# A change to a kernel

A Trainium2 kernel in Tile. Each change is traced through the code before it is run; then its result is given, and at the end why.

## The inputs

From the reference program:

~~~python
kernel_name = 'mk_seq_postln_d1_jaxref_r4_21fde0'
_drawn_inputs = setup_inputs
def setup_inputs(seed: int=0):
    np.random.seed(seed)
    _w = jnp.asarray
    def _L0_attn_setup():
        import jax, jax.numpy as jnp
        import numpy as np
        D_MODEL = 512
        NUM_HEADS = 16
        HEAD_DIM = D_MODEL // NUM_HEADS
        def _rotary(x, head_dim):
            T = x.shape[-2]
            pos = jnp.arange(T, dtype=jnp.float32)[:, None]
            dim = jnp.arange(head_dim // 2, dtype=jnp.float32)[None, :]
            angle = pos * (1.0 / jnp.power(10000.0, 2.0 * dim / head_dim))
            cos = jnp.cos(angle)
            sin = jnp.sin(angle)
            x1 = x[..., :head_dim // 2]
            x2 = x[..., head_dim // 2:]
            return jnp.concatenate([x1 * cos - x2 * sin, x2 * cos + x1 * sin], axis=-1)
        key = jax.random.key(seed)
        ks = jax.random.split(key, 9)
        B, T, D, H, HD = (2, 512, D_MODEL, NUM_HEADS, HEAD_DIM)
        s = 1.0 / np.sqrt(D)
        return {'x': jax.random.normal(ks[0], (B, T, D), jnp.float32), 'Wq': jax.random.normal(ks[1], (D, D), jnp.float32) * s, 'bq': jnp.zeros((D,), jnp.float32), 'Wk': jax.random.normal(ks[2], (D, HD), jnp.float32) * s, 'bk': jnp.zeros((HD,), jnp.float32), 'Wv': jax.random.normal(ks[3], (D, HD), jnp.float32) * s, 'bv': jnp.zeros((HD,), jnp.float32), 'Wo': jax.random.normal(ks[4], (D, D), jnp.float32) * s, 'bo': jnp.zeros((D,), jnp.float32)}
    _L0_attn_in = _L0_attn_setup()
    def _L0_ffn_setup():
        import jax, jax.numpy as jnp
        import numpy as np
        EPS = 1e-08
        def _quantize(w):
            gamma = jnp.mean(jnp.abs(w))
            return jnp.clip(jnp.round(w / (gamma + EPS)), -1.0, 1.0)
        def _bitlinear(x, w):
            return jnp.matmul(x, _quantize(w).T)
        key = jax.random.key(seed)
        k1, k2, k3, k4 = jax.random.split(key, 4)
        d, h = (512, 1408)
        x = jax.random.normal(k1, (4, 512, d), dtype=jnp.float32)
        w1 = jax.random.normal(k2, (h, d), dtype=jnp.float32)
        w2 = jax.random.normal(k3, (h, d), dtype=jnp.float32)
        w3 = jax.random.normal(k4, (d, h), dtype=jnp.float32)
        return {'x': x, 'w1': w1, 'w2': w2, 'w3': w3}
    _L0_ffn_in = _L0_ffn_setup()
    _d = {'L0_attn_x': _L0_attn_in['x'], 'L0_attn_Wq': _L0_attn_in['Wq'], 'L0_attn_bq': _L0_attn_in['bq'], 'L0_attn_Wk': _L0_attn_in['Wk'], 'L0_attn_bk': _L0_attn_in['bk'], 'L0_attn_Wv': _L0_attn_in['Wv'], 'L0_attn_bv': _L0_attn_in['bv'], 'L0_attn_Wo': _L0_attn_in['Wo'], 'L0_attn_bo': _L0_attn_in['bo'], 'L0_ffn_w1': _L0_ffn_in['w1'], 'L0_ffn_w2': _L0_ffn_in['w2'], 'L0_ffn_w3': _L0_ffn_in['w3']}
    _x0 = _d['L0_attn_x']
    _d['L0_attn_x'] = jax.random.normal(jax.random.fold_in(jax.random.key(seed), 1), (4, 512, 512), dtype=_x0.dtype)
    del _x0
    return _d
def setup_inputs(seed=0):
    import zlib
    import numpy as np
    out = dict(_drawn_inputs(seed))
    spreads = {'L0_attn_bq': (0.0, 0.553),
     'L0_attn_bk': (0.0, 0.764),
     'L0_attn_bv': (0.0, 0.1),
     'L0_attn_bo': (0.0, 0.1)}
    factors = {}
    for name, (base, spread) in spreads.items():
        noise = np.random.default_rng([zlib.crc32(name.encode()), seed]).standard_normal(out[name].shape)
        drawn = base * np.exp(spread * noise) if base else spread * noise
        out[name] = jnp.asarray(drawn.astype(out[name].dtype))
    for name, factor in factors.items():
        out[name] = (out[name] * factor).astype(out[name].dtype)
    return out
~~~

## The kernel

This version passes the check below.

~~~python
from contextlib import ExitStack
import concourse.bass as bass
import concourse.tile as tile
from concourse import mybir
from concourse.bass import ts
from concourse.masks import make_identity
from concourse._compat import with_exitstack
F32 = mybir.dt.float32
F32R = mybir.dt.float32r
BF16 = mybir.dt.bfloat16
I32 = mybir.dt.int32
AF = mybir.ActivationFunctionType
ALU = mybir.AluOpType
AX = mybir.AxisListType
PSUM = bass.MemoryType.PSUM
DRAM = bass.MemoryType.DRAM
P = 128
HD = 32
HALF = HD // 2
LN_EPS = 1e-5
Q_EPS = 1e-8
@with_exitstack
def postln_block(
    ctx: ExitStack,
    tc: tile.TileContext,
    x: bass.AP,
    xT: bass.AP,
    wq: bass.AP,
    bq: bass.AP,
    wkv: bass.AP,
    bkv: bass.AP,
    wo: bass.AP,
    bo: bass.AP,
    wf: bass.AP,
    cos: bass.AP,
    sin: bass.AP,
    out: bass.AP,
):
    nc = tc.nc
    B, T, D = x.shape
    NC = D // P
    NT = T // P
    NF = wf.shape[1]
    NG = P // HD
    SCALE = 1.0 / float(HD) ** 0.5
    W = 512
    WARM = 24
    const = ctx.enter_context(tc.tile_pool(name="const", bufs=1))
    small = ctx.enter_context(tc.tile_pool(name="small", bufs=2))
    work = ctx.enter_context(tc.tile_pool(name="work", bufs=2))
    xp = ctx.enter_context(tc.tile_pool(name="xp", bufs=8))
    hp = ctx.enter_context(tc.tile_pool(name="hp", bufs=8))
    wp = ctx.enter_context(tc.tile_pool(name="wp", bufs=4))
    esp = ctx.enter_context(tc.tile_pool(name="esp", bufs=6))
    dram = ctx.enter_context(tc.tile_pool(name="dram", bufs=1, space=DRAM))
    ps_sc = ctx.enter_context(tc.tile_pool(name="ps_sc", bufs=2, space=PSUM))
    ps_acc = ctx.enter_context(tc.tile_pool(name="ps_acc", bufs=1, space=PSUM))
    ps_mm = ctx.enter_context(tc.tile_pool(name="ps_mm", bufs=2, space=PSUM))
    pin = tc.keep_in_program_order
    def mm(out, lhsT, rhs, start, stop):
        tc.keep_in_program_order(nc.tensor.matmul(out, lhsT=lhsT, rhs=rhs, start=start, stop=stop))
    def move(out, in_):
        pin(nc.sync.dma_start(out=out, in_=in_))
    def transpose(out, in_, identity):
        tc.keep_in_program_order(nc.tensor.transpose(out, in_, identity))
    ident = const.tile([P, P], F32, name="ident")
    make_identity(nc, ident)
    ones = const.tile([P, P], F32, name="ones")
    nc.gpsimd.memset(ones, 1.0)
    ones_r = const.tile([P, P], F32R, name="ones_r")
    nc.gpsimd.memset(ones_r.bitcast(F32), 1.0)
    one_i = const.tile([P, NT], I32, name="one_i")
    nc.gpsimd.memset(one_i, 1)
    wkv_sb = const.tile([P, NC, P], F32, name="wkv_sb")
    wq_sb = const.tile([P, NC, NC, P], F32, name="wq_sb")
    wo_sb = const.tile([P, NC, D], F32, name="wo_sb")
    bq_sb = const.tile([P, NC], F32, name="bq_sb")
    bkv_sb = const.tile([P, 1], F32, name="bkv_sb")
    bo_sb = const.tile([P, D], F32, name="bo_sb")
    cos_sb = const.tile([P, T], F32, name="cos_sb")
    sin_sb = const.tile([P, T], F32, name="sin_sb")
    class Batch:
        def __init__(self):
            self.transposed = -1
            self.negm, self.mx, self.ctxT, self.qT, self.xT = {}, {}, {}, [], []
    batches = [Batch() for _ in range(B)]
    chunks = iter([(b, c) for b in range(B) for c in range(NC)])
    def load_xT(n):
        for _ in range(n):
            b, c = next(chunks, (None, None))
            if b is not None:
                batches[b].xT.append(work.tile([P, T], F32, tag="xT", name="xT", bufs=6))
                move(batches[b].xT[c], xT[b, :, c, :])
    move(wkv_sb, wkv)
    load_xT(NC)
    move(wq_sb[:, 0], wq[:, 0])
    move(bkv_sb, bkv)
    move(bq_sb, bq)
    move(cos_sb, cos)
    move(sin_sb, sin)
    for c in range(1, NC):
        move(wq_sb[:, c], wq[:, c])
    load_xT(2)
    warm = ps_mm.tile([P, P], F32, tag="mm", name="warm")
    for _ in range(WARM):
        mm(warm, ones, ones, True, True)
    kept = [[dram.tile([P, W], F32R, name=f"w{m}_{f}") for f in range(NF)] for m in range(3)]
    def quantized():
        order = ((0, False), (1, False), (0, True), (2, False), (1, True), (2, True))
        jobs = [(m, last, f) for m, last in order for f in range(NF)]
        raws, part, hi = {}, {}, {}
        def load(k):
            if k < len(jobs):
                m, _, f = jobs[k]
                raws[k] = wp.tile([P, W], F32, tag="wd", name="raw", bufs=5)
                nc.gpsimd.dma_start(out=raws[k], in_=wf[m, f])
        AHEAD = 3
        for k in range(AHEAD):
            load(k)
        for k, (m, last, f) in enumerate(jobs):
            load(k + AHEAD)
            raw = raws.pop(k)
            if not last:
                if f == 0:
                    part[m] = small.tile([P, NF], F32, tag="part", name="part", bufs=3)
                junk = work.tile([P, W], BF16, tag="th", name="junk")
                pin(nc.scalar.activation(junk, raw, AF.Abs, accum_out=part[m][:, f : f + 1]))
            else:
                if f == 0:
                    row = small.tile([P, 1], F32, tag="row", name="row")
                    nc.vector.tensor_reduce(row, part[m], AX.X, ALU.add)
                    pg = ps_mm.tile([P, 1], F32, tag="mm", name="pg")
                    mm(pg, ones, row, True, True)
                    gamma = small.tile([P, 1], F32, tag="gamma", name="gamma")
                    nc.vector.tensor_scalar(gamma, pg, 1.0 / (NF * W * P), Q_EPS, ALU.mult, ALU.add)
                    hi[m] = small.tile([P, 1], F32, tag="hi", name="hi")
                    nc.vector.tensor_scalar(hi[m], gamma, 0.5, None, ALU.mult)
                sgn = work.tile([P, W], BF16, tag="th", name="sgn")
                pin(nc.scalar.activation(sgn, raw, AF.Sign, bias=hi[m]))
                q = wp.tile([P, W], F32R, tag="wg", name="q")
                pin(nc.vector.scalar_tensor_tensor(q, raw, hi[m], sgn, ALU.is_gt, ALU.min))
                nc.gpsimd.dma_start(out=kept[m][f].bitcast(F32), in_=q.bitcast(F32))
            yield
    swap = [(i + HALF) % HD for i in range(HD)]
    def rotated(outs, src, bias, r, n, pool):
        w = work.tile([P, T], F32, tag="rot_b", name="w")
        a = work.tile([P, T], F32, tag="rot_c", name="a", bufs=1)
        if pool:
            nc.gpsimd.tensor_tensor(a[0:n], r[0:n], cos_sb[0:n], ALU.mult)
        else:
            nc.vector.scalar_tensor_tensor(a[0:n], src[0:n], bias[0:n], cos_sb[0:n], ALU.add, ALU.mult)
        nc.vector.stream_shuffle(w[0:n], r[0:n], swap)
        nc.vector.tensor_tensor(w[0:n], w[0:n], sin_sb[0:n], ALU.mult)
        for out, rows in outs:
            nc.vector.tensor_tensor(out, a[rows], w[rows], ALU.add)
    def project_in(b):
        s = batches[b]
        n = P - HD
        pk = ps_mm.tile([P, T], F32, tag="mm", name="pk")
        for c in range(NC):
            mm(pk, wkv_sb[:, c, :], s.xT[c], c == 0, c == NC - 1)
            if c == 1:
                yield -1.8
        kv = work.tile([P, T], F32, tag="rot_a", name="kv")
        nc.scalar.activation(kv, pk, AF.Identity, bias=bkv_sb)
        s.kT = work.tile([P, T], F32, tag="kT", name="kT", bufs=3)
        rotated(
            [(s.kT[0:n], slice(0, n)), (s.kT[n:P], slice(0, HD))], pk, bkv_sb, kv, n, b == 0
        )
        yield 1.8
        s.qT = []
        for c in range(NC):
            while 2 * NC + 2 <= b * NC + c and now - NT * (b * NC + c - 2 * NC - 2) < NT:
                yield 0
            pq = ps_mm.tile([P, T], F32, tag="mm", name="pq")
            for d in range(NC):
                mm(pq, wq_sb[:, c, d, :], s.xT[d], d == 0, d == NC - 1)
                if d == 1:
                    yield -1.8
            r = work.tile([P, T], F32, tag="rot_a", name="r")
            nc.scalar.activation(r, pq, AF.Identity, bias=bq_sb[:, c : c + 1])
            s.qT.append(work.tile([P, T], F32, tag="qT", name="qT", bufs=10))
            rotated(
                [(s.qT[c], slice(0, P))], pq, bq_sb[:, c : c + 1], r, P, b == 0
            )
            if c == 0:
                pv = ps_mm.tile([P, NT, HD], F32, tag="mm", name="pv")
                for t in range(NT):
                    transpose(pv[:, t, :], kv[n:P, ts(t, P)], ident[n:P, n:P])
                s.v = work.tile([P, NT, HD], F32, tag="v", name="v", bufs=3)
                nc.scalar.copy(s.v, pv)
            yield 1.8
        load_xT(NC)
    def maxima(b, c, t):
        s = batches[b]
        if t == 0:
            s.mx[c] = small.tile([P, NG, NT], F32, tag="mx", name="mx")
        for j in range(2):
            ps = ps_sc.tile([P, 2, T], F32, tag="sc", name="ps")
            for i in range(2):
                rows = ts(2 * j + i, HD)
                mm(ps[:, i, :], s.qT[c][rows, ts(t, P)], s.kT[rows, :], True, True)
            with tc.high_priority():
                nc.vector.tensor_reduce(s.mx[c][:, 2 * j : 2 * j + 2, t], ps, AX.X, ALU.max)
    def spread(b, c):
        s = batches[b]
        pm = ps_mm.tile([NG * NT, P], F32, tag="mm", name="pm")
        transpose(pm, s.mx[c].rearrange("p i t -> p (i t)"), ident)
        m = small.tile([NG * NT, 2, P], F32R, tag="m", name="m")
        mH, mL = m[:, 0, :], m[:, 1, :]
        nc.scalar.mul(mH, pm, -1.0)
        nc.vector.scalar_tensor_tensor(mL, pm, -1.0, mH.bitcast(F32), ALU.mult, ALU.subtract)
        s.negm[c] = work.tile([P, T], F32R, tag="negm", name="negm", bufs=3)
        yield
        rows = dram.tile([2, NG, T], F32, tag="rows", name="rows", bufs=3)
        move(rows.rearrange("n i (t k) -> (i t) n k", k=P), m.bitcast(F32))
        yield
        for n in range(2):
            move(s.negm[c].bitcast(F32).rearrange("(i r) k -> i r k", r=HD)[:, n], rows[n])
        yield
    def scores(b, c, t):
        s = batches[b]
        pss = []
        for j in range(2):
            ps = ps_sc.tile([P, 2, T], F32, tag="sc", name="ps")
            pss.append(ps)
            for i in range(2):
                rows = ts(2 * j + i, HD)
                mm(ps[:, i, :], s.kT[rows, ts(t, P)], s.qT[c][rows, :], True, False)
        for j, ps in enumerate(pss):
            for i in range(2):
                rows = slice(HD * (2 * j + i), HD * (2 * j + i) + 2)
                mm(ps[:, i, :], ones_r[rows, :], s.negm[c][rows, :], False, True)
        es = []
        for j, ps in enumerate(pss):
            e = esp.tile([P, 2, T], F32, tag="es", name="es")
            with tc.high_priority():
                nc.scalar.activation(e, ps, AF.Exp, scale=SCALE)
            es.append(e)
        if b > 0:
            if t == 0:
                s.first = es
            elif t == 1:
                s.total = [work.tile([P, 2, T], F32, tag=f"total{j}", name="total", bufs=1) for j in range(2)]
                for j in range(2):
                    nc.gpsimd.tensor_tensor(s.total[j], s.first[j], es[j], ALU.add)
            else:
                for j in range(2):
                    nc.gpsimd.tensor_tensor(s.total[j], s.total[j], es[j], ALU.add)
        return es
    def columns(out, left, right, start, stop):
        for i in range(NG):
            mm(out[ts(i, HD), :], left, right[i // 2][:, i % 2, :], start, stop)
    def weigh(b, c, t, es):
        s = batches[b]
        if t == 0:
            s.acc = ps_acc.tile([P, T], F32, tag="acc", name="acc")
            s.ctxT[c] = work.tile([P, T], F32, tag="ctxT", name="ctxT", bufs=6)
        columns(s.acc, s.v[:, t, :], es, t == 0, t == NT - 1)
        if b == 0:
            if t == 0:
                s.den = ps_acc.tile([P, T], F32, tag="den", name="den")
            columns(s.den, ones[:, 0:HD], es, t == 0, t == NT - 1)
        if t == NT - 1:
            nc.scalar.copy(s.ctxT[c], s.acc)
    def normalize(b, c):
        s = batches[b]
        if b > 0:
            s.den = ps_acc.tile([P, T], F32, tag="den", name="den")
            columns(s.den, ones[:, 0:HD], s.total, True, True)
        sums = work.tile([P, T], F32, tag="sums", name="sums", bufs=1)
        nc.scalar.copy(sums, s.den)
        yield
        flat = [dram.tile([NG, T], F32, tag=f"flat{i}", name="flat", bufs=3) for i in range(2)]
        move(flat[0], sums.rearrange("(i r) k -> i r k", r=HD)[:, 0])
        yield
        few = small.tile([P, NG * T // P], F32, tag="few", name="few")
        move(few, flat[0].rearrange("i (r j) -> (i r) j", r=HD))
        yield
        pin(nc.vector.reciprocal(few, few))
        move(flat[1].rearrange("i (r j) -> (i r) j", r=HD), few)
        yield
        rden = work.tile([P, T], F32, tag="rden", name="rden", bufs=1)
        for i in range(NG):
            move(rden[ts(i, HD), :], flat[1][i].partition_broadcast(HD))
        yield
        pin(nc.gpsimd.tensor_tensor(s.ctxT[c], s.ctxT[c], rden, ALU.mult))
        yield
    def layernorm(hs, mv):
        n = len(hs)
        v, y, a, shift = (
            small.tile([P, NT], F32, tag=f"ln{k}", name="ln")[:, 0:n] for k in range(4)
        )
        half = small.tile([P, NT], I32, tag="half", name="half")[:, 0:n]
        nc.vector.tensor_scalar(v, mv[:, :, 1], LN_EPS, None, ALU.add)
        nc.vector.tensor_tensor(half, v.bitcast(I32), one_i[:, 0:n], ALU.logical_shift_right)
        nc.vector.tensor_scalar(y.bitcast(I32), half, -1.0, float(0x5F3759DF), ALU.mult, ALU.add)
        for _ in range(3):
            nc.vector.tensor_tensor(a, y, y, ALU.mult)
            nc.vector.scalar_tensor_tensor(a, a, -0.5, v, ALU.mult, ALU.mult)
            nc.vector.scalar_tensor_tensor(y, a, 1.5, y, ALU.add, ALU.mult)
        nc.vector.scalar_tensor_tensor(shift, mv[:, :, 0], -1.0, y, ALU.mult, ALU.mult)
        for t, h in enumerate(hs):
            nc.scalar.activation(h, h, AF.Identity, bias=shift[:, t : t + 1], scale=y[:, t : t + 1])
    def stats(h, mv, t):
        st = small.tile([P, 6], F32, tag="st", name="st", bufs=4)
        nc.vector.bn_stats(st, h)
        nc.vector.bn_aggr(mv[:, t, :], st)
    def load_x(b):
        batches[b].x = []
        for t in range(NT):
            xt = xp.tile([P, D], F32, tag="x", name="xt")
            move(xt, x[b, ts(t, P), :])
            nc.gpsimd.tensor_tensor(xt, xt, bo_sb, ALU.add)
            batches[b].x.append(xt)
        yield
    def split(head, tail, whole):
        nc.scalar.copy(head, whole)
        nc.vector.tensor_tensor(tail, whole, head.bitcast(F32), ALU.subtract)
    def load_weight(m, f):
        tag, bufs = ("wd", 5) if m == 2 else ("wg", 4)
        w = wp.tile([P, W], F32R, tag=tag, name=tag, bufs=bufs)
        move(w.bitcast(F32), kept[m][f].bitcast(F32))
        return w
    def project_out(b):
        s = batches[b]
        s.transposed = 0
        mv = small.tile([P, NT, 2], F32, tag="mv", name="mv")
        for t in range(NT):
            po = ps_mm.tile([P, D], F32, tag="mm", name="po")
            for c in range(NC):
                mm(po, s.ctxT[c][:, ts(t, P)], wo_sb[:, c, :], c == 0, c == NC - 1)
                if c == 1:
                    yield -1.8
            nc.vector.tensor_tensor(s.x[t], s.x[t], po, ALU.add)
            stats(s.x[t], mv, t)
            if t == NT - 1:
                layernorm(s.x, mv)
                ready = slot + 3
            yield 1.8
        while slot < ready or (b and not batches[b - 1].y_done):
            yield 0
        s.y = [work.tile([P, NC, T], F32R, tag=f"y{i}", name=f"y{i}", bufs=1) for i in range(2)]
        s.y_done = False
        for t in range(NT):
            pt = ps_mm.tile([P, NC, P], F32, tag="mm", name="pt")
            for c in range(NC):
                transpose(pt[:, c, :], s.x[t][:, ts(c, P)], ident)
            split(s.y[0][:, :, ts(t, P)], s.y[1][:, :, ts(t, P)], pt)
            s.transposed = t + 1
            yield 0.9
        s.w = [load_weight(m, 0) for m in range(2)] + [load_weight(0, 1)]
        fill.add(feed_forward(b))
    def feed_forward(b):
        s = batches[b]
        mv = small.tile([P, NT, 2], F32, tag="mv2", name="mv2")
        after = [(m, f) for f in range(NF) for m in range(2)][3:]
        parts = [range(f, min(f + 4, NF)) for f in range(0, NF, 4)]
        w3 = [[] for _ in parts]
        th = {}
        def product(k, m):
            w = s.w.pop(0).rearrange("p (c m) -> p c m", c=NC)
            if after:
                s.w.append(load_weight(*after.pop(0)))
            if len(w3[k]) < len(parts[k]):
                w3[k].append(load_weight(2, parts[k][len(w3[k])]))
            g = ps_mm.tile([P, T], F32, tag="mm", name="gu")
            for c in range(NC):
                for i, part in enumerate(s.y):
                    mm(g, w[:, c, :], part[:, c, :], c == 0 and i == 0, c == NC - 1 and i == 1)
            return g
        def gate(k, f):
            th[f] = work.tile([P, T], F32, tag="th", name="th")
            nc.scalar.activation(th[f], product(k, 0), AF.Tanh, scale=0.5)
        for k, fs in enumerate(parts):
            h = []
            for f in fs:
                if f not in th:
                    gate(k, f)
                    yield 1.9
                up = product(k, 1)
                hw = work.tile([P, T], F32, tag="hw", name="hw")
                nc.vector.scalar_tensor_tensor(hw, th[f], 1.0, up, ALU.add, ALU.mult)
                h.append([hp.tile([P, T], F32R, tag="h", name=f"h{i}") for i in range(2)])
                split(*h[-1], hw)
                s.y_done = f == NF - 1
                yield 1.9
            if fs[-1] + 1 < NF:
                gate(k + 1, fs[-1] + 1)
                yield 1.9
            for t in range(NT):
                while fs[-1] + 1 == NF and b + 1 < B and 0 <= batches[b + 1].transposed <= t:
                    yield 0
                po = ps_mm.tile([P, D], F32, tag="mm", name="po")
                for n, w in enumerate(w3[k]):
                    for i in range(2):
                        mm(
                            po,
                            h[n][i][:, ts(t, P)],
                            w,
                            n == 0 and i == 0,
                            n == len(fs) - 1 and i == 1,
                        )
                nc.vector.scalar_tensor_tensor(s.x[t], po, 0.5, s.x[t], ALU.mult, ALU.add)
                if fs[-1] + 1 == NF:
                    stats(s.x[t], mv, t)
                    if b + 1 == B:
                        layernorm(s.x[t : t + 1], mv[:, t : t + 1, :])
                        late.append((slot + 1, store(b, t)))
                    elif t == NT - 1:
                        layernorm(s.x, mv)
                yield 0.24 * 2 * len(fs)
        if b + 1 < B:
            for t in range(NT):
                late.append((slot + 2, store(b, t)))
    def store(b, t):
        move(out[b, ts(t, P), :], batches[b].x[t])
        yield
    class Fill:
        def __init__(self):
            self.gens, self.urgent, self.due, self.turn, self.open = [], [], 0.0, True, None
        def add(self, gen):
            self.gens.append(gen)
        def next_of(self, gens):
            while gens:
                length = next(gens[0], None)
                if length is not None:
                    self.open = gens if length < 0 else None
                    return abs(length)
                gens.pop(0)
            return None
        def one(self):
            if self.open is not None:
                return self.next_of(self.open)
            kinds = (self.urgent, self.gens) if self.turn else (self.gens, self.urgent)
            for gens in kinds:
                length = self.next_of(gens)
                if length:
                    self.turn = gens is self.gens
                    return length
            return 0
        def draw(self, us):
            self.due += us
            least = us > 0
            while least or self.due > 0.9:
                least = False
                length = self.one()
                if not length:
                    self.due = 0.0
                    break
                self.due -= length
    fill = Fill()
    weights = quantized()
    def quantize(n):
        for _ in range(n):
            next(weights, None)
    steps = [(b, c, t) for b in range(B) for c in range(NC) for t in range(NT)]
    LEAD = 6
    PER = NC * NT
    late = []
    slot = 0
    now = -1
    def next_slot(us):
        nonlocal slot
        slot += 1
        fill.draw(us)
        for entry in list(late):
            if slot >= entry[0] and next(entry[1], "end") == "end":
                late.remove(entry)
    def find_maxima(n):
        if n >= len(steps):
            return
        b, c, t = steps[n]
        while len(batches[b].qT) <= c:
            fill.one()
        maxima(b, c, t)
        if t == NT - 1:
            late.append((slot + (1 if now < 0 else 2), spread(b, c)))
    def feed(b):
        fill.urgent.append(project_out(b))
        yield
    fill.add(project_in(0))
    while not batches[0].qT:
        fill.one()
    for b in range(1, B):
        fill.add(project_in(b))
    for n in range(LEAD):
        find_maxima(n)
        quantize(2)
        next_slot(3.0)
        if n == 0:
            move(wo_sb, wo.rearrange("(c p) m -> p c m", p=P))
            move(bo_sb, bo.partition_broadcast(P))
    last = None
    for n, (b, c, t) in enumerate(steps):
        now = n
        pace = (1.8, 4.0, 4.8, 4.6)[b]
        es = scores(b, c, t)
        if last is not None:
            weigh(*last)
        last = (b, c, t, es)
        if t == NT - 1:
            begin = slot + (4 if b else 3)
            late.append((begin, normalize(b, c)))
            if c == NC - 1:
                late.append((begin + 6, feed(b)))
                late.append((slot + 4, load_x(b)))
        next_slot(0.4 * pace if b else 0)
        find_maxima(n + LEAD)
        quantize(4)
        next_slot(0.6 * pace if b else pace)
    weigh(*last)
    while late:
        next_slot(3.0)
    while fill.gens or fill.urgent or late:
        next_slot(4.0)
def kernel(
    L0_attn_x, L0_attn_Wq, L0_attn_bq, L0_attn_Wk, L0_attn_bk, L0_attn_Wv, L0_attn_bv,
    L0_attn_Wo, L0_attn_bo, L0_ffn_w1, L0_ffn_w2, L0_ffn_w3,
):
    import numpy as np
    import concourse.bacc as bacc
    from concourse.bass_utils import run_bass_kernel_spmd
    f32 = np.float32
    B, T, D = L0_attn_x.shape
    F = L0_ffn_w1.shape[0]
    NC, NF = D // P, F // P
    pos = np.arange(T, dtype=f32)[:, None]
    dim = np.arange(HALF, dtype=f32)[None, :]
    angle = pos * (f32(1.0) / np.power(f32(10000.0), f32(2.0) * dim / f32(HD)))
    c, s = np.cos(angle).T, np.sin(angle).T
    cos = np.tile(np.concatenate([c, c]), (P // HD, 1))
    sin = np.tile(np.concatenate([-s, s]), (P // HD, 1))
    def tiles(w):
        return np.asarray(w).reshape(NF, P, NC, P).transpose(0, 3, 2, 1).reshape(NF, P, D)
    wk, wv = np.asarray(L0_attn_Wk), np.asarray(L0_attn_Wv)
    bk, bv = np.asarray(L0_attn_bk), np.asarray(L0_attn_bv)
    ins = {
        "x": L0_attn_x,
        "xT": np.asarray(L0_attn_x).reshape(B, T, NC, P).transpose(0, 3, 2, 1),
        "wq": np.asarray(L0_attn_Wq).reshape(NC, P, NC, P).transpose(1, 2, 0, 3),
        "bq": np.asarray(L0_attn_bq).reshape(-1, P).T,
        "wkv": np.concatenate([wk, wk, wk, wv], axis=1).reshape(NC, P, P).transpose(1, 0, 2),
        "bkv": np.concatenate([bk, bk, bk, bv])[:, None],
        "wo": L0_attn_Wo,
        "bo": L0_attn_bo,
        "wf": np.stack(
            [tiles(L0_ffn_w1), tiles(L0_ffn_w2), np.asarray(L0_ffn_w3).T.reshape(NF, P, D)]
        ),
        "cos": cos,
        "sin": sin,
    }
    nc = bacc.Bacc("TRN2", target_bir_lowering=False, num_devices=1)
    arrays, args = {}, []
    for name, a in ins.items():
        a = np.ascontiguousarray(a)
        arrays[f"in_{name}"] = a
        args.append(
            nc.dram_tensor(f"in_{name}", a.shape, mybir.dt.from_np(a.dtype), kind="ExternalInput").ap()
        )
    args.append(nc.dram_tensor("out_0", L0_attn_x.shape, F32, kind="ExternalOutput").ap())
    with tile.TileContext(nc) as tc:
        postln_block(tc, *args)
    r = run_bass_kernel_spmd(nc, [arrays], core_ids=[0])
    return r.results[0]["out_0"]
~~~

## The check

Each version is built for the chip and then run in the instruction-level simulator with its race detector on. The run must end, and the outputs must be finite and agree with the reference within bounds. A version can fail by a data race, a semaphore race, a deadlock, NaN or inf, wrong values, a read of memory that it has not written, or a refusal by the build. The simulator fills memory that was never written with NaN and refuses most reads of bytes that still belong to an earlier tile. Tile gives a tile its slot at its first write; tiles of one tag take their slots in the order in which the code first writes them, while other ready work may be reordered; a deadlock over slots is found when the kernel is built. The race detector takes semaphore waits and drains, with what follows from them, as order. Queue order serves between TensorE's matmuls and transposes, except in the row-tile case below; on another engine it does not order a compute instruction's write after an earlier compute instruction's read, whatever the distance. It also counts as data races, when nothing orders them, two engines on one PSUM bank and 32-partition quadrant, reads included; two matmuls from different row tiles of one tiling mode into one bank and quadrant; and two Pool instructions in which different Q7 cores both read or both write the same 16 partitions, the cores being counted from each operand's start partition. A wait on an engine's compute instruction covers its earlier compute instructions. Most reads of SBUF or PSUM bytes last written under another tensor's name are refused, padding included.

## Change 1, to the kernel above

~~~diff
--- before.py
+++ after.py
@@ -71,18 +71,20 @@
     nc.gpsimd.memset(ones_r.bitcast(F32), 1.0)
     one_i = const.tile([P, NT], I32, name="one_i")
     nc.gpsimd.memset(one_i, 1)
-    wkv_sb = const.tile([P, NC, P], F32, name="wkv_sb")
-    wq_sb = const.tile([P, NC, NC, P], F32, name="wq_sb")
+    wkv_sb = hp.tile([P, NC, P], F32, tag="h", name="wkv_sb")
+    wq_sb = [hp.tile([P, NC, P], F32, tag="h", name="wq_sb") for _ in range(NC)]
+    cos_sb = hp.tile([P, T], F32, tag="h", name="cos_sb")
+    sin_sb = hp.tile([P, T], F32, tag="h", name="sin_sb")
     wo_sb = const.tile([P, NC, D], F32, name="wo_sb")
     bq_sb = const.tile([P, NC], F32, name="bq_sb")
     bkv_sb = const.tile([P, 1], F32, name="bkv_sb")
     bo_sb = const.tile([P, D], F32, name="bo_sb")
-    cos_sb = const.tile([P, T], F32, name="cos_sb")
-    sin_sb = const.tile([P, T], F32, name="sin_sb")
     class Batch:
         def __init__(self):
             self.transposed = -1
-            self.negm, self.mx, self.ctxT, self.qT, self.xT = {}, {}, {}, [], []
+            self.negm, self.mx, self.ctxT, self.xT = {}, {}, {}, []
+            self.qd, self.q = {}, {}
+            self.done = 0
     batches = [Batch() for _ in range(B)]
     chunks = iter([(b, c) for b in range(B) for c in range(NC)])
     def load_xT(n):
@@ -93,13 +95,13 @@
                 move(batches[b].xT[c], xT[b, :, c, :])
     move(wkv_sb, wkv)
     load_xT(NC)
-    move(wq_sb[:, 0], wq[:, 0])
+    move(wq_sb[0], wq[:, 0])
     move(bkv_sb, bkv)
     move(bq_sb, bq)
     move(cos_sb, cos)
     move(sin_sb, sin)
     for c in range(1, NC):
-        move(wq_sb[:, c], wq[:, c])
+        move(wq_sb[c], wq[:, c])
     load_xT(2)
     warm = ps_mm.tile([P, P], F32, tag="mm", name="warm")
     for _ in range(WARM):
@@ -142,6 +144,9 @@
                 nc.gpsimd.dma_start(out=kept[m][f].bitcast(F32), in_=q.bitcast(F32))
             yield
     swap = [(i + HALF) % HD for i in range(HD)]
+    def halves(head, tail, whole):
+        nc.scalar.copy(head, whole)
+        nc.gpsimd.tensor_tensor(tail, whole, head.bitcast(F32), ALU.subtract)
     def rotated(outs, src, bias, r, n, pool):
         w = work.tile([P, T], F32, tag="rot_b", name="w")
         a = work.tile([P, T], F32, tag="rot_c", name="a", bufs=1)
@@ -156,52 +161,72 @@
     def project_in(b):
         s = batches[b]
         n = P - HD
+        while now < NC * NT * (b - 2):
+            yield 0
         pk = ps_mm.tile([P, T], F32, tag="mm", name="pk")
         for c in range(NC):
             mm(pk, wkv_sb[:, c, :], s.xT[c], c == 0, c == NC - 1)
-            if c == 1:
-                yield -1.8
         kv = work.tile([P, T], F32, tag="rot_a", name="kv")
         nc.scalar.activation(kv, pk, AF.Identity, bias=bkv_sb)
         s.kT = work.tile([P, T], F32, tag="kT", name="kT", bufs=3)
         rotated(
             [(s.kT[0:n], slice(0, n)), (s.kT[n:P], slice(0, HD))], pk, bkv_sb, kv, n, b == 0
         )
-        yield 1.8
-        s.qT = []
+        s.kr = work.tile([P, T], F32R, tag="kr", name="kr", bufs=3)
+        nc.scalar.copy(s.kr, s.kT)
+        low = slice(P // 2, P)
+        nc.gpsimd.tensor_tensor(s.kr[low], s.kT[low], s.kr[low].bitcast(F32), ALU.subtract)
+        yield 3.6
         for c in range(NC):
-            while 2 * NC + 2 <= b * NC + c and now - NT * (b * NC + c - 2 * NC - 2) < NT:
-                yield 0
             pq = ps_mm.tile([P, T], F32, tag="mm", name="pq")
             for d in range(NC):
-                mm(pq, wq_sb[:, c, d, :], s.xT[d], d == 0, d == NC - 1)
-                if d == 1:
-                    yield -1.8
+                mm(pq, wq_sb[c][:, d, :], s.xT[d], d == 0, d == NC - 1)
             r = work.tile([P, T], F32, tag="rot_a", name="r")
             nc.scalar.activation(r, pq, AF.Identity, bias=bq_sb[:, c : c + 1])
-            s.qT.append(work.tile([P, T], F32, tag="qT", name="qT", bufs=10))
-            rotated(
-                [(s.qT[c], slice(0, P))], pq, bq_sb[:, c : c + 1], r, P, b == 0
-            )
+            q = work.tile([P, T], F32, tag="q", name="q")
+            rotated([(q, slice(0, P))], pq, bq_sb[:, c : c + 1], r, P, b == 0)
+            q2 = work.tile([P, 2, T], F32R, tag="q2", name="q2")
+            halves(q2[:, 0, :], q2[:, 1, :], q)
+            s.done = c + 1
+            late.append((slot + 3, store_q(b, c, q, q2)))
             if c == 0:
                 pv = ps_mm.tile([P, NT, HD], F32, tag="mm", name="pv")
                 for t in range(NT):
                     transpose(pv[:, t, :], kv[n:P, ts(t, P)], ident[n:P, n:P])
                 s.v = work.tile([P, NT, HD], F32, tag="v", name="v", bufs=3)
                 nc.scalar.copy(s.v, pv)
-            yield 1.8
+            yield 3.6
         load_xT(NC)
-    def maxima(b, c, t):
-        s = batches[b]
-        if t == 0:
+    def store_q(b, c, q, q2):
+        whole = dram.tile([P, T], F32, tag="qw", name="qw", bufs=B * NC)
+        parts = dram.tile([NG, 2, HD, T], F32R, tag="qp", name="qp", bufs=B * NC)
+        move(whole, q)
+        for i in range(NG):
+            move(
+                parts[i].rearrange("n r t -> r n t").bitcast(F32), q2[ts(i, HD)].bitcast(F32)
+            )
+        batches[b].qd[c] = (whole, parts)
+        yield
+    def load_q(b, c):
+        q = batches[b].q[c] = work.tile([P, T], F32, tag="qT", name="qT", bufs=3)
+        move(q, batches[b].qd[c][0])
+    def load_head(b, c, i):
+        q = work.tile([P, T], F32R, tag="qr", name="qr", bufs=5)
+        for n in range(2):
+            move(
+                q[ts(n, P // 2)].bitcast(F32),
+                batches[b].qd[c][1][i].rearrange("n r t -> (n r) t").bitcast(F32),
+            )
+        return q
+    def maximum(b, c, i, t, q, own):
+        s = batches[b]
+        if i == 0 and t == 0:
             s.mx[c] = small.tile([P, NG, NT], F32, tag="mx", name="mx")
-        for j in range(2):
-            ps = ps_sc.tile([P, 2, T], F32, tag="sc", name="ps")
-            for i in range(2):
-                rows = ts(2 * j + i, HD)
-                mm(ps[:, i, :], s.qT[c][rows, ts(t, P)], s.kT[rows, :], True, True)
-            with tc.high_priority():
-                nc.vector.tensor_reduce(s.mx[c][:, 2 * j : 2 * j + 2, t], ps, AX.X, ALU.max)
+        pool, tag = (ps_acc, "den") if own else (ps_mm, "mm")
+        ps = pool.tile([P, T], F32, tag=tag, name="pmax")
+        mm(ps, q[:, ts(t, P)], s.kr, True, True)
+        with tc.high_priority():
+            nc.vector.tensor_reduce(s.mx[c][:, i, t : t + 1], ps, AX.X, ALU.max)
     def spread(b, c):
         s = batches[b]
         pm = ps_mm.tile([NG * NT, P], F32, tag="mm", name="pm")
@@ -226,7 +251,7 @@
             pss.append(ps)
             for i in range(2):
                 rows = ts(2 * j + i, HD)
-                mm(ps[:, i, :], s.kT[rows, ts(t, P)], s.qT[c][rows, :], True, False)
+                mm(ps[:, i, :], s.kT[rows, ts(t, P)], s.q[c][rows, :], True, False)
         for j, ps in enumerate(pss):
             for i in range(2):
                 rows = slice(HD * (2 * j + i), HD * (2 * j + i) + 2)
@@ -257,12 +282,13 @@
             s.acc = ps_acc.tile([P, T], F32, tag="acc", name="acc")
             s.ctxT[c] = work.tile([P, T], F32, tag="ctxT", name="ctxT", bufs=6)
         columns(s.acc, s.v[:, t, :], es, t == 0, t == NT - 1)
-        if b == 0:
-            if t == 0:
-                s.den = ps_acc.tile([P, T], F32, tag="den", name="den")
-            columns(s.den, ones[:, 0:HD], es, t == 0, t == NT - 1)
         if t == NT - 1:
             nc.scalar.copy(s.ctxT[c], s.acc)
+    def count(b, c, t, es):
+        s = batches[b]
+        if t == 0:
+            s.den = ps_acc.tile([P, T], F32, tag="den", name="den")
+        columns(s.den, ones[:, 0:HD], es, t == 0, t == NT - 1)
     def normalize(b, c):
         s = batches[b]
         if b > 0:
@@ -330,14 +356,12 @@
             po = ps_mm.tile([P, D], F32, tag="mm", name="po")
             for c in range(NC):
                 mm(po, s.ctxT[c][:, ts(t, P)], wo_sb[:, c, :], c == 0, c == NC - 1)
-                if c == 1:
-                    yield -1.8
             nc.vector.tensor_tensor(s.x[t], s.x[t], po, ALU.add)
             stats(s.x[t], mv, t)
             if t == NT - 1:
                 layernorm(s.x, mv)
                 ready = slot + 3
-            yield 1.8
+            yield 3.6
         while slot < ready or (b and not batches[b - 1].y_done):
             yield 0
         s.y = [work.tile([P, NC, T], F32R, tag=f"y{i}", name=f"y{i}", bufs=1) for i in range(2)]
@@ -418,20 +442,17 @@
         yield
     class Fill:
         def __init__(self):
-            self.gens, self.urgent, self.due, self.turn, self.open = [], [], 0.0, True, None
+            self.gens, self.urgent, self.due, self.turn = [], [], 0.0, True
         def add(self, gen):
             self.gens.append(gen)
         def next_of(self, gens):
             while gens:
                 length = next(gens[0], None)
                 if length is not None:
-                    self.open = gens if length < 0 else None
-                    return abs(length)
+                    return length
                 gens.pop(0)
             return None
         def one(self):
-            if self.open is not None:
-                return self.next_of(self.open)
             kinds = (self.urgent, self.gens) if self.turn else (self.gens, self.urgent)
             for gens in kinds:
                 length = self.next_of(gens)
@@ -441,9 +462,7 @@
             return 0
         def draw(self, us):
             self.due += us
-            least = us > 0
-            while least or self.due > 0.9:
-                least = False
+            while self.due > 0.9:
                 length = self.one()
                 if not length:
                     self.due = 0.0
@@ -456,48 +475,72 @@
             next(weights, None)
     steps = [(b, c, t) for b in range(B) for c in range(NC) for t in range(NT)]
     LEAD = 6
-    PER = NC * NT
     late = []
     slot = 0
     now = -1
-    def next_slot(us):
+    heads = {}
+    HEADS = 3
+    def due():
         nonlocal slot
         slot += 1
-        fill.draw(us)
         for entry in list(late):
             if slot >= entry[0] and next(entry[1], "end") == "end":
                 late.remove(entry)
-    def find_maxima(n):
-        if n >= len(steps):
+    def ask(k):
+        for n in range(len(heads), min(k + 1, len(steps))):
+            b, c, i = steps[n]
+            if c not in batches[b].qd:
+                break
+            heads[n] = load_head(b, c, i)
+    def find_maxima(k, t, own=False):
+        if k >= len(steps):
             return
-        b, c, t = steps[n]
-        while len(batches[b].qT) <= c:
-            fill.one()
-        maxima(b, c, t)
-        if t == NT - 1:
+        b, c, i = steps[k]
+        if t == 0:
+            ask(k + HEADS)
+            while k not in heads:
+                if batches[b].done <= c:
+                    fill.one()
+                due()
+                ask(k)
+        maximum(b, c, i, t, heads[k], own)
+        if i == NG - 1 and t == NT - 1:
             late.append((slot + (1 if now < 0 else 2), spread(b, c)))
     def feed(b):
         fill.urgent.append(project_out(b))
         yield
     fill.add(project_in(0))
-    while not batches[0].qT:
-        fill.one()
     for b in range(1, B):
         fill.add(project_in(b))
+    for _ in range(3):
+        fill.one()
+        due()
     for n in range(LEAD):
-        find_maxima(n)
-        quantize(2)
-        next_slot(3.0)
+        for t in range(NT):
+            find_maxima(n, t)
+            if t % 2:
+                fill.draw(2.0)
+                due()
         if n == 0:
             move(wo_sb, wo.rearrange("(c p) m -> p c m", p=P))
             move(bo_sb, bo.partition_broadcast(P))
+        if n == 2:
+            load_q(0, 0)
+        quantize(1)
     last = None
     for n, (b, c, t) in enumerate(steps):
         now = n
-        pace = (1.8, 4.0, 4.8, 4.6)[b]
+        part = (1.15, 4.0, 4.8, 4.6)[b] / 3
+        if t == 1 and n + NT <= len(steps) - 1:
+            load_q(*steps[n + NT - 1][:2])
+        own = n > NC * NT + 3
+        find_maxima(n + LEAD, 0, own)
         es = scores(b, c, t)
         if last is not None:
             weigh(*last)
+        find_maxima(n + LEAD, 1)
+        if last is not None and last[0] == 0:
+            count(*last)
         last = (b, c, t, es)
         if t == NT - 1:
             begin = slot + (4 if b else 3)
@@ -505,15 +548,18 @@
             if c == NC - 1:
                 late.append((begin + 6, feed(b)))
                 late.append((slot + 4, load_x(b)))
-        next_slot(0.4 * pace if b else 0)
-        find_maxima(n + LEAD)
-        quantize(4)
-        next_slot(0.6 * pace if b else pace)
+        fill.draw(part)
+        due()
+        find_maxima(n + LEAD, 2, own)
+        quantize(3)
+        fill.draw(part)
+        find_maxima(n + LEAD, 3)
+        fill.draw(part)
+        due()
     weigh(*last)
-    while late:
-        next_slot(3.0)
     while fill.gens or fill.urgent or late:
-        next_slot(4.0)
+        fill.draw(3.0)
+        due()
 def kernel(
     L0_attn_x, L0_attn_Wq, L0_attn_bq, L0_attn_Wk, L0_attn_bk, L0_attn_Wv, L0_attn_bv,
     L0_attn_Wo, L0_attn_bo, L0_ffn_w1, L0_ffn_w2, L0_ffn_w3,
~~~

### Trace

1. The diff, in order.
   - Constants: `wkv_sb`, four `wq_sb`, `cos_sb` and `sin_sb` move to `hp`, tag "h", 8 slots.
   - `Batch` gains `qd`, `q`, `done`.
   - `halves` is a ScalarE copy plus a Pool subtract.
   - `project_in` gates on `now`, writes `kr` (F32R, bufs=3), `q` and `q2` (bufs=2), and defers `store_q`.
   - `store_q`, `load_q` and `load_head` are DRAM round trips through `qw`/`qp`, then tag "qT" (3) and "qr" (5).
   - `maximum` is a one-bank PSUM tile from "mm" or "den".
   - `count` is split from `weigh`.
   - `Fill` loses `open` and `least`.
   - The driver has new `due`, `ask`, `find_maxima`, and new paces.

2. Space. Const loses 2+8+2+2 = 14 KiB. Work gains kr 6, q 4, q2 8, qr 10 = 28 KiB; qT falls from 10 to 3 slots, -14 KiB. Net 0. PSUM: ps_sc 4 banks, acc 1, den 1, mm 2 = 8. Both are unchanged.

3. Tag "h". Seven constants take seven of eight slots. Can an `h` tile wait on `wq_sb` while a later `project_in` still needs it? `fill.gens` is served from `gens[0]` only; `project_in(0..3)` are queued before `fill.add(feed_forward(b))`. So every reader of the constants is issued before the first `h`, and the matmul order is pinned. Closed by `gens.pop(0)`.

4. Values in `maximum`. `parts[i]` holds head i as 32 head rows then 32 tail rows; `load_head` puts these 64 rows at partitions 0 and 64. `kT` repeats k four times. `kr[0:64]` is rounded k twice, `kr[64:128]` is k minus rounded k. The K=128 product is (qh+ql)·kh + (qh+ql)·kl, the full score. Output is [128 queries, 512 keys], reduced to `mx[c][:, i, t : t + 1]`, the layout `spread` transposes. Both matmul operands are F32R. All 128 rows are written before the read.

5. Startup. Three `fill.one(); due()` pairs give k, c=0 (store due at slot 4), c=1 (slot 5); slot is 3. `find_maxima(0, 0)`: `ask` breaks, `due()` makes slot 4, `store_q(0,0)` runs, and `ask(0)` loads the head. The twelve lead draws of 2.0 issue c=2, c=3, then k and c=0..3 of batch 1, leaving due = -1.2. `load_q(0, 0)` at n=2 finds `qd[0]`.

6. Main loads. At step n with t=1, `load_q(*steps[n + 3][:2])`: n=1 gives (0,1), n=13 gives (1,0), n=57 gives (3,3), n=61 is skipped. Heads up to n+5 were already used, so `qd` exists. "qr" holds at most k..k+3, four of five. "qT" holds two of three.

7. `negm` before `scores`. Group c ends at k=4c+3, issued in step 4c-3. `spread` starts at slot+2: parts one and two run in step 4c-2, part three in 4c-1, then scores at 4c. Group 0 ends in lead n=3 and finishes in n=4. The write is traced before the read.

8. "den". `count` writes for batch 0 through n=16. For n=15, `normalize` begins at slot+3, the first `due()` of n=16, after `count(*last)`. `own` starts at n=20. For b>0, den is written and copied in one stage. `s.total` is read in the second `due()` of the t=0 step, before t=1 reallocates it. No overlap.

9. Could batch 3 overwrite `kT`, `v` or `kr` of batch 0? `while now < NC * NT * (b - 2)` holds it to n≥16, past scores(15); `weigh(*last)` of step 15 precedes the draws of n=16. The last `kr` read of batch 0 is at n=9. Closed. Project_in(2) needs five units; the fifth is drawn near n=14.

10. Slower drawing and slots. Removing `least` could delay `project_out` beyond `ctxT`'s six slots, or `store(1)` behind `load_x(3)` on the pinned sync queue.
    - `project_out(0)` is added at n=19 and finishes its projections about n=24; the seventh `ctxT` copy is at n=28.
    - For x: project_in(3) 18, three project_outs 18 each, FF(0) and FF(1) about 63 each: 198 µs of units. Budget over n=16..63 is 64+76.8+73.6 = 214. Idle waits cost a few µs.
    - FF(0) ends near n=44, before `load_x(2)` at n=49. FF(1) ends near n=61, stores two slots later; `load_x(3)` comes after n=63. It closes with roughly 13 µs of margin.

11. Quantized weights. Six in the lead plus three per step reach 66 at n=19. The first `load_weight` is around n=25. Written before read.

12. `q2`/`q` with two slots: `store_q` comes three slots after the write. A third tile may be traced first in a burst, but the store depends only on the earlier tile, and earlier sync moves depend only on work traced before them. No cycle.

13. The Pool subtract on `low = slice(P // 2, P)` starts at partition 64. By the check's count its core 0 serves partitions 64–79, while the next Pool instruction from partition 0 (`a[0:n]` or `halves`) gives those to core 4. Nothing in data orders that next instruction after it. Do they share bytes? `kr` is touched by Pool only here; `kT[low]` is read by Pool only here. The Trainium skill (GPSIMD Engine Reference) warns of a later instruction reading partitions that another core wrote; no such bytes exist: the input `kr[low]` comes from ScalarE, and the consumer is TensorE. If the rule concerns partitions regardless of tile, this is a race; whether the builder adds a wait is not shown. This stays open.

14. Operand legality: the Pool ops have SBUF operands only, equal start partitions, fp32-sized elements. A Pool write into F32R is new; VectorE does the same in `split`. The Trainium skill does not say that it is refused.

15. Weighing. Slots, indices, values and the fill schedule close. The riskiest access is the Pool subtract into `s.kr[low]`; its bytes meet no other Pool instruction, and its reader `mm(ps, q[:, ts(t, P)], s.kr, ...)` is on TensorE with a tracked dependency. The forecast is a pass, with a data race from the offset Pool operand as the main alternative.

Verdict before the run: it passes the check (chance of passing: 66 in 100).

### Result

The version passed the check.

## Why change 1 passed

A near version deadlocked:

~~~text
DeadlockException: Deadlock detected!
Tile pmax_1685 (needed by I-1686, InstMatmult from kernel.py::61) is waiting for a slot of tag 'den' of pool 'ps_acc' (bufs=1); all of that tag's slots are held by den_1489.
Tile raw_1741 (needed by I-1742, InstDMACopy from kernel.py::118) is waiting for a slot of tag 'wd' of pool 'wp' (bufs=5); all of that tag's slots are held by raw_1651, raw_1658, raw_1665, raw_1719, raw_1726.
If the tiles on a line above must be live at the same time, raise bufs= for their tag or give some of them another tag.
  line 607, in kernel: with tile.TileContext(nc) as tc:
~~~

From that version to this one:

~~~diff
--- before.py
+++ after.py
@@ -534,5 +534,6 @@
         if t == 1 and n + NT <= len(steps) - 1:
             load_q(*steps[n + NT - 1][:2])
-        find_maxima(n + LEAD, 0, b > 0)
+        own = n > NC * NT + 3
+        find_maxima(n + LEAD, 0, own)
         es = scores(b, c, t)
         if last is not None:
@@ -550,5 +551,5 @@
         fill.draw(part)
         due()
-        find_maxima(n + LEAD, 2, b > 0)
+        find_maxima(n + LEAD, 2, own)
         quantize(3)
         fill.draw(part)
~~~

The delicate place is the single-slot tag "den" of `ps_acc`. It serves the softmax sums and, when `own` is true, the `pmax` tile of `maximum`.

In batch 0, the sums for step n are issued one step late. Step 15's `count(*last)` runs in step 16, after that step's `find_maxima(n + LEAD, 0, own)`. Only then, in the first `due()` of step 16, does `normalize` run `nc.scalar.copy(sums, s.den)`.

The near version passed `b > 0` there, true from n=16. Its `pmax` matmul stands before the last `count` matmuls. `mm` pins TensorE order, so `pmax` waits for den's slot, while den waits for matmuls and a copy that come later. The message names the tag and holder: `pmax_1685` waits for 'den', held by `den_1489`. That this is batch 0's last group is likely, from the code. The `raw_1741` line is likely a knock-on.

`own = n > NC * NT + 3` first holds at n=20. Batch 0's den has been copied by then. From batch 1 on, `normalize` allocates den, runs `columns` and issues the copy in one stage, and each `pmax` is followed at once by its reduce. No den tile stays open across a borrowed one.

The deciding rule comes from the check's statement of Tile (slot at first write, tag order as written) together with the code's pinning.

On a chip. No chip run of this version is shown, and a pass in the simulator leaves that open.

The trace in hindsight. Step 8 decided it: count through n=16, copy in that step's first `due()`, `own` from n=20. It did not spell out the pinned-order cycle that an earlier start would make, but its facts close it.

Step 10 is false in one number: "before `load_x(2)` at n=49". It is queued at n=47 with `slot + 4`; two dues fall in step 47 and two in 48, so it starts in the second `due()` of n=48. By the trace's estimate of n=44 the margin remains.

Steps 10 and 11 rest partly on estimated unit times. Step 13's open doubt, the Pool subtract from partition 64, and step 14's Pool write into F32R are settled for this build and simulator run only.

To carry over. When a change lends a single-slot PSUM tag to a second kind of tile, find the step in which the old tile's last pinned matmul and its copy are issued, and check that the first borrowed tile is written after both.
